# A change to a kernel

A Trainium2 kernel in raw Bass. Each change is traced through the code before it is run; then its result is given, and at the end why.

## The inputs

From the reference program:

~~~python
kernel_name = 'mk_decoder_postln_d4_seqx_r4_60b82e'
~~~

The reference program's inputs, by name, type and shape:

~~~text
x: float32 [8, 100, 256]
ctx_1024: float32 [8, 361, 256]
mask_SxS_bc0: bool [100, 100]
mask_Bx1xSxS2_ik0: int32 [8, 1, 100, 361]
L0_attn_Wq: float32 [256, 256]
L0_attn_Wk: float32 [256, 256]
L0_attn_Wv: float32 [256, 256]
L0_attn_Wo: float32 [256, 256]
L0_xattn_Wq: float32 [256, 256]
L0_xattn_bq: float32 [256]
L0_xattn_Wk: float32 [256, 256]
L0_xattn_bk: float32 [256]
L0_xattn_Wv: float32 [256, 256]
L0_xattn_bv: float32 [256]
L0_xattn_Wp: float32 [256, 256]
L0_xattn_bp: float32 [256]
L0_ffn_weight: float32 [256, 256]
L0_ffn_ln_gamma: float32 [256]
L0_ffn_ln_beta: float32 [256]
L1_attn_w_in: float32 [1024, 256]
L1_attn_w_conv: float32 [512, 1, 4]
L1_attn_w_xproj: float32 [96, 512]
L1_attn_w_dt: float32 [512, 64]
L1_attn_b_dt: float32 [512]
L1_attn_A_log: float32 [512, 16]
L1_attn_D: float32 [512]
L1_attn_w_out: float32 [256, 512]
L1_xattn_Wq: float32 [256, 1024]
L1_xattn_bq: float32 [1024]
L1_xattn_Wk: float32 [256, 1024]
L1_xattn_bk: float32 [1024]
L1_xattn_Wv: float32 [256, 1024]
L1_xattn_bv: float32 [1024]
L1_xattn_Wo: float32 [1024, 256]
L1_xattn_bo: float32 [256]
L1_ffn_wq: float32 [256, 256]
L1_ffn_wk: float32 [256, 256]
L1_ffn_wv: float32 [256, 256]
L1_ffn_wp: float32 [256, 256]
L1_ffn_wo: float32 [256, 256]
L1_ffn_ln1_g: float32 [256]
L1_ffn_ln1_b: float32 [256]
L1_ffn_ln2_g: float32 [256]
L1_ffn_ln2_b: float32 [256]
L1_ffn_sel_w: float32 [256, 32]
L1_ffn_keys: float32 [32, 256, 128]
L1_ffn_values: float32 [32, 128, 256]
L2_attn_norm_w: float32 [256]
L2_attn_Wq: float32 [256, 256]
L2_attn_Wk: float32 [256, 256]
L2_attn_Wv: float32 [256, 256]
L2_attn_Wbeta: float32 [8, 256]
L2_attn_bbeta: float32 [8]
L2_attn_Wig: float32 [8, 256]
L2_attn_big: float32 [8]
L2_attn_Wog: float32 [8, 256]
L2_attn_bog: float32 [8]
L2_attn_Wout: float32 [256, 256]
L2_attn_bout: float32 [256]
L2_xattn_Wq: float32 [256, 256]
L2_xattn_Wk: float32 [256, 256]
L2_xattn_Wv: float32 [256, 256]
L2_xattn_hist_W: float32 [256, 512]
L2_xattn_hist_b: float32 [512]
L2_xattn_hist_ln_g: float32 [512]
L2_xattn_hist_ln_b: float32 [512]
L2_xattn_ctx_W1: float32 [512, 128]
L2_xattn_ctx_b1: float32 [128]
L2_xattn_ctx_W2: float32 [128, 1]
L2_xattn_ctx_b2: float32 [1]
L2_xattn_kg_W1: float32 [512, 256]
L2_xattn_kg_b1: float32 [256]
L2_xattn_kg_ln_g: float32 [256]
L2_xattn_kg_ln_b: float32 [256]
L2_xattn_kg_W2: float32 [256, 144]
L2_xattn_kg_b2: float32 [144]
L2_xattn_proj_W: float32 [256, 256]
L2_xattn_proj_b: float32 [256]
L2_ffn_gate_w: float32 [15, 256]
L2_ffn_fc1_w: float32 [15, 512, 256]
L2_ffn_fc1_b: float32 [15, 512]
L2_ffn_geglu_mult: float32 [15, 256]
L2_ffn_fc2_w: float32 [15, 256, 256]
L2_ffn_fc2_b: float32 [15, 256]
L2_ffn_s_fc1_w: float32 [1024, 256]
L2_ffn_s_fc1_b: float32 [1024]
L2_ffn_s_geglu_mult: float32 [512]
L2_ffn_s_fc2_w: float32 [256, 512]
L2_ffn_s_fc2_b: float32 [256]
L3_attn_wqk: float32 [256, 256]
L3_attn_wov: float32 [256, 256]
L3_xattn_W_q: float32 [256, 256]
L3_xattn_W_k: float32 [256, 256]
L3_xattn_W_v: float32 [256, 256]
L3_xattn_W_o: float32 [256, 256]
L3_ffn_g_shared: float32 [256]
L3_ffn_W1_s: float32 [2, 256, 1024]
L3_ffn_b1_s: float32 [2, 1024]
L3_ffn_W2_s: float32 [2, 1024, 256]
L3_ffn_b2_s: float32 [2, 256]
L3_ffn_g_routed: float32 [256]
L3_ffn_W1_r: float32 [8, 256, 1024]
L3_ffn_b1_r: float32 [8, 1024]
L3_ffn_W2_r: float32 [8, 1024, 256]
L3_ffn_b2_r: float32 [8, 256]
L3_ffn_centroids: float32 [256, 8]
~~~

## The kernel

This version passes the check below. Parts that the changes do not touch are left out, as marked.

~~~python
from collections import namedtuple
from contextlib import ExitStack, contextmanager
import numpy as np
import concourse.bass as bass
import concourse.mybir as mybir
F32 = mybir.dt.float32
F32R = mybir.dt.float32r
I32 = mybir.dt.int32
U8 = mybir.dt.uint8
ALU = mybir.AluOpType
ACT = mybir.ActivationFunctionType
AX = mybir.AxisListType
B, S, D = 8, 100, 256
KEYS = 361
P = 128
KT = D // P
TOK = B * S
KROWS = 121
# ... lines 19 to 44 left out
NORM_SEMS = ["y_ready", "resid_ready", "stats_ready", "meanvar_ready", "vareps_ready", "rstd_ready",
             "xnew_ready", "xnew_turned", "x_stored", "affine_step"]
def norm_sum_vector(dve, st, s, y, x_b, bias, j=0):
# ... lines 48 to 55 left out
def norm_stats_vector(dve, st, s, j=0):
    dve.bn_stats(st.stats[:, j, :], st.resid[:, j, :]).then_inc(s.stats_ready, 1)
    dve.wait_ge(s.stats_ready, j + 1)
    dve.bn_aggr(st.meanvar[:, j, :], st.stats[:, j, :]).then_inc(s.meanvar_ready, 1)
def normalise_vector(dve, st, s, j=0, gain=None, shift=None):
# ... lines 61 to 71 left out
def rstd_pool(pool, st, s, j=0, eps=1e-5):
    pool.wait_ge(s.meanvar_ready, j + 1)
    pool.tensor_scalar(st.vareps[:, j:j + 1], st.meanvar[:, j, 1:2], eps, None, ALU.add).then_inc(s.vareps_ready, 1)
    pool.wait_ge(s.vareps_ready, j + 1)
    pool.tensor_tensor(st.rstd[:, j:j + 1], st.vareps[:, j:j + 1], st.minus_half[0:S, 0:1], ALU.pow).then_inc(s.rstd_ready, 1)
def store_pool(pool, st, s, x_b, j=0):
    pool.wait_ge(s.xnew_ready, j + 1)
    pool.tensor_copy(x_b, st.xnew[:, j, :]).then_inc(s.x_stored, 1)
def turn_tensor(pe, st, s, bank, j=0):
    pe.wait_ge(s.xnew_ready, j + 1)
    for k in range(KT):
        last = pe.transpose(st.ps[:, bank, k * S:(k + 1) * S], st.xnew[:, j, k * P:(k + 1) * P], st.ident[0:S, 0:S])
    last.then_inc(s.xnew_turned, 1)
def store_scalar(act, st, s, bank, xt_b, j=0):
# ... lines 86 to 88 left out
    def sb(n, shape):
        return ctx.enter_context(nc.sbuf_tensor(f"{name}_{n}", shape, F32))
    wide = State()
    wide.ps, wide.ident, wide.minus_half, wide.xnew = st.ps, st.ident, st.minus_half, st.X
    wide.resid = sb("all_resid", [S, B, D])
# ... lines 94 to 103 left out
def attention(nc, st, name, heads, hd, cross, w, bias=None, plus_one=False, mask=None, mask_dram=None,
              rope=None, xT=None, inner=None, bd=None, conv=None, per_turn=TURN):
# ... lines 106 to 119 left out
    bias = bias or {}
# ... lines 121 to 146 left out
        for i, (kind, part) in enumerate(parts):
            table[-1 if j == 0 else (j - 1) * groups + i * (groups - 1) // len(parts)].append((kind, j, part))
    through = [x for n in sorted(table) for x in table[n] if x[0] not in ("o", "norm")]
    place = {x: c for c, x in enumerate(through)}
    side_bank = lambda x: 6 + place[x] % 2
    with ExitStack() as ctx:
        def sb(n, shape, dt=F32):
            return ctx.enter_context(nc.sbuf_tensor(f"{name}_{n}", shape, dt))
        norm = st if per_turn == TURN else all_batches(nc, ctx, st, f"{name}_heads")
# ... lines 156 to 159 left out
        kT = sb("kT", [P, 2, nf, nk]) if not own else None
        nv = per_turn if width <= D else 2
        vals = sb("vals", [krows, nv, ktiles, width])
        probs = sb("probs", [S, n_probs, pg, nkp])
        probsT = sb("probsT", [krows, 2, pg * ktiles * S])
        nmax, rsum, rinv = sb("nmax", [S, per_turn, heads]), sb("rsum", [S, per_turn, heads]), sb("rinv", [S, per_turn, heads])
        o_sb, oT = sb("o_sb", [S, 2, width]), sb("oT", [P, 2, nf, S])
# ... lines 167 to 181 left out
            def _(pool):
                pool.memset(probs[:], 0.0).then_inc(s.buffers_cleared, 1)
                pool.memset(vals[:], 0.0).then_inc(s.buffers_cleared, 1)
                if conv:
                    pool.memset(sm[:], 0.0).then_inc(s.buffers_cleared, 1)
        sems = ["xcur_ready", "ctx_ready", "kern_ready", "side_ready", "side_copied0", "side_copied1", "q_rotated", "k_rotated", "rope_step",
                "q_spread", "scores_ready", "masked_ready", "max_ready", "exp_done", "probs_turned", "probsT_ready", "values_done",
                "rsum_ready", "rinv_ready", "o_ready", "mask_loaded", "mask_ready", "bd_loaded", "first_tap", "tap_done", "sm_ready",
                "pool_tap", "rows_dve", "summed", "x_summed", "bias_added"]
# ... lines 191 to 216 left out
            def x_b(j):
                return st.X[:, batch(j), :]
# ... lines 219 to 572 left out
def quad_attention(nc, st, name, w, bias=None, plus_one=False, rope=None, mask_dram=None):
    H, HD = 16, 16
    quads = B * QUADS
    T = 3
    rows = [min(KROWS, KEYS - t * KROWS) for t in range(T)]
    S_BANK, T_BANK, O_BANK, SIDE = 0, 4, 6, 7
    HALF = B // 2
    with ExitStack() as ctx:
        def sb(n, shape, dt=F32):
            return ctx.enter_context(nc.sbuf_tensor(f"{name}_{n}", shape, dt))
        norm = all_batches(nc, ctx, st, f"{name}_heads")
        q_pad = sb("q_pad", [P, 2, KT, B, S])
        kT = sb("kT", [P, 2, KT, KEYS])
        vals = sb("vals", [KROWS, 2, T, KT * PER_QUAD, 2 * 2, HD])
        probs = sb("probs", [S, 2, PER_QUAD, T * KROWS])
        probsT = sb("probsT", [KROWS, 2, PER_QUAD, T * S])
        nmax = sb("nmax", [S, 2, PER_QUAD])
        rsum, rinv = sb("rsum", [S, B, H]), sb("rinv", [S, B, H])
        r_sb, o_norm = sb("r_sb", [P, 2, KT * S]), sb("o_norm", [P, 2, KT * S])
        rinv_wide = sb("rinv_wide", [S, 2, D])
# ... lines 593 to 598 left out
        sems = ["vals_set", "probs_set", "shift_set", "x_biased",
                "q_ready", "q_copied", "k_ready", "k_copied", "v_ready", "v_copied",
                "scores_ready", "max_ready", "exp_done", "turned", "even_copied", "odd_copied", "values_done",
                "sums_ready", "inv_ready", "inv_widened", "inv_spread", "inv_copied", "o_ready", "y_added",
                "rk_ready", "rk_copied", "rope_step", "rq_ready", "q_cos", "q_sin", "q_sum", "mask_loaded0", "mask_loaded1", "mask_ready", "masked_ready"]
# ... lines 604 to 665 left out
                def _(sp):
                    for j in range(B):
                        if j >= 2:
                            sp.wait_ge(s.mask_ready, j - 1)
                        sp.dma_start(mask_i[:, j % 2, :], mask_dram[j]).then_inc((s.mask_loaded0, s.mask_loaded1)[j % 2], 16)
# ... lines 671 to 856 left out
                def copy_turned(h):
                    n, a = divmod(h, 2)
                    act.wait_ge(s.turned, 2 * h + 2)
                    if n >= 2:
                        act.wait_ge(s.values_done, n - 1)
                    act.activation(probsT[:, n % 2, 2 * a + 1, :], turned_tile(1), ACT.Copy).then_inc(s.odd_copied, 1)
# ... lines 863 to 946 left out
                def copy_turned(h):
                    n, a = divmod(h, 2)
                    dve.wait_ge(s.turned, 2 * h + 1)
                    if n >= 2:
                        dve.wait_ge(s.values_done, n - 1)
                    dve.tensor_copy(probsT[:, n % 2, 2 * a, :], turned_tile(0)).then_inc(s.even_copied, 1)
# ... lines 953 to 990 left out
def self_heads(nc, st, name, w, bias=None, mask=None, conv=None):
    H, HD = 16, 16
    G = PER_QUAD
    T_BANK, O_BANK, SIDE = 4, 6, 7
    HALF = B // 2
    with ExitStack() as ctx:
        def sb(n, shape, dt=F32):
            return ctx.enter_context(nc.sbuf_tensor(f"{name}_{n}", shape, dt))
        norm = all_batches(nc, ctx, st, f"{name}_heads")
        q_pad = sb("q_pad", [P, 2, KT, B, S])
        kT = sb("kT", [P, KT, B, S])
        vals = sb("vals", [S, 2, KT * G, 2 * 2, HD])
        s_sb = sb("s_sb", [S, 3, G, S])
        probs = sb("probs", [S, 3, G, S])
        probsT = sb("probsT", [S, 2, G, G * S])
        nmax = sb("nmax", [S, 3, G])
        rsum, rinv = sb("rsum", [S, B, H]), sb("rinv", [S, B, H])
        rinv_wide = sb("rinv_wide", [S, 2, D])
        r_sb, o_norm = sb("r_sb", [P, 2, KT * S]), sb("o_norm", [P, 2, KT * S])
        kept = sb("kept", [S, 3, G, S + 2]) if conv else None
        taps = sb("taps", [S, 2, H * 3 * TAP_PITCH]) if conv else None
        sems = ["vals_set", "kept_set", "x_biased", "q_ready", "q_even_copied", "q_odd_copied", "k_ready", "k_copied", "v_ready", "v_copied",
                "scores_ready", "masked_ready", "exp_done", "turned", "even_copied", "odd_copied", "values_done",
                "inv_ready", "inv_widened", "inv_spread", "inv_copied", "o_ready", "y_added",
                "kept_ready", "conv_ready", "taps_loaded0", "taps_loaded1"]
        with stage_sems(nc, sems + NORM_SEMS) as s, nc.Block() as block:
# ... lines 1017 to 1053 left out
                def _(sp):
                    for j in range(B):
                        if j >= 2:
                            sp.wait_ge(s.conv_ready, G * (j - 1))
                        sp.dma_start(taps[:, j % 2, :], conv.windows(j)).then_inc((s.taps_loaded0, s.taps_loaded1)[j % 2], 16)
# ... lines 1059 to 1074 left out
            def _(pe):
# ... lines 1076 to 1086 left out
                def on_the_side(kind, j, part=0):
# ... lines 1088 to 1105 left out
                def scores(j):
# ... lines 1107 to 1114 left out
                    for n in range(G):
                        m, par = divmod(n, 2)
                        for r in range(G):
                            group = slice(SLOT * r, SLOT * (r + 1))
                            last = pe.matmul(score_bank(r)[:, n, :], q_pad[group, par, m, j, :], kT[group, m, j, :], start=True, stop=True,
                                             tile_position=(SLOT * r, 0))
# ... lines 1121 to 1132 left out
                def turn(g):
# ... lines 1134 to 1142 left out
                def values(j):
# ... lines 1144 to 1194 left out
            def _(act):
# ... lines 1196 to 1200 left out
                def copy_out(kind, j, part=0):
# ... lines 1202 to 1211 left out
                def exponentials(g):
# ... lines 1213 to 1216 left out
                    for n in range(G):
                        hd = head(r, n)
                        last = act.activation(probs[:, g % 3, n, :], s_sb[:, g % 3, n, :], ACT.Exp, scale=-1.0, bias=nmax[:, g % 3, n:n + 1],
                                              accum_out=rsum[:, j, hd:hd + 1])
                    last.then_inc(s.exp_done, 1)
                def copy_turned(g):
                    j, r = divmod(g, G)
                    act.wait_ge(s.turned, g + 1)
                    if j >= 2:
                        act.wait_ge(s.values_done, j - 1)
                    act.activation(probsT[:, j % 2, r, :], turned_tile(g), ACT.Copy).then_inc(s.odd_copied, 1)
# ... lines 1228 to 1256 left out
            def _(dve):
# ... lines 1258 to 1278 left out
                def maxima(g):
# ... lines 1280 to 1290 left out
                def copy_turned(g):
                    j, r = divmod(g, G)
                    dve.wait_ge(s.turned, g + 1)
                    if j >= 2:
                        dve.wait_ge(s.values_done, j - 1)
                    dve.tensor_copy(probsT[:, j % 2, r, :], turned_tile(g)).then_inc(s.even_copied, 1)
                def inverses(j):
                    dve.wait_ge(s.exp_done, G * (j + 1))
                    dve.reciprocal(rinv[:, j, :], rsum[:, j, :]).then_inc(s.inv_ready, 1)
                def outputs(j):
                    dve.wait_ge(s.values_done, j + 1)
                    dve.wait_ge(s.inv_copied, j + 1)
                    dve.tensor_tensor(o_norm[:, j % 2, :], o_tile, r_sb[:, j % 2, :], ALU.mult).then_inc(s.o_ready, 1)
                def add_output(j):
                    dve.wait_ge(s.y_ready, j + 1)
                    if bias is not None:
                        dve.wait_ge(s.x_biased, j + 1)
                    dve.tensor_tensor(norm.resid[:, j, :], side[0:S, 0:D], x_b(j) if bias is None else norm.resid[:, j, :], ALU.add).then_inc(s.y_added, 1)
                    dve.wait_ge(s.y_added, j + 1)
# ... lines 1310 to 1312 left out
                for j in range(B + 2):
# ... lines 1314 to 1334 left out
                    if j >= 2:
                        normalise_vector(dve, norm, s, j - 2)
                    if j < B:
                        maxima(G * j + (2 if conv else 3))
                    if conv and 1 <= j <= B:
                        outputs(j - 1)
                    if j < B:
                        copy_turned(G * j)
                    if j + 1 < B:
                        copy_values(j + 1)
                    if conv and j < B:
# ... lines 1346 to 1351 stand in the diff
    wt = st.w["f2w"]
    with ExitStack() as ctx:
        def sb(n, shape, dt=F32):
            return ctx.enter_context(nc.sbuf_tensor(f"l0f_{n}", shape, dt))
        xq = sb("xq", [S, B, D])
        stats, mv = sb("stats", [S, B, 6]), sb("mv", [S, B, 2])
        vareps, rstd = sb("vareps", [S, B]), sb("rstd", [S, B])
        wabs, beta = sb("wabs", [P, 1]), sb("beta", [P, 4])
# ... lines 1360 to 1362 left out
        with stage_sems(nc, ["ones_set", "wabs_ready", "wsum_ready", "beta_step", "stats_done", "mv_done",
# ... lines 1364 to 1366 left out
            def _(pool):
# ... lines 1368 to 1371 left out
                pool.tensor_tensor(rstd[:], vareps[:], st.minus_half[0:S, :].to_broadcast([S, B]), ALU.pow).then_inc(s.rstd_done, 1)
# ... lines 1373 to 1375 left out
            def _(pe):
                pe.wait_ge(s.ones_set, 1)
                pe.wait_ge(s.wabs_ready, 1)
                pe.matmul(st.ps[:, 0, 0:1], ones[:], wabs[:], start=True, stop=True).then_inc(s.wsum_ready, 1)
            @block.vector
            def _(dve):
                dve.tensor_reduce(wabs[:], wt, AX.X, ALU.add, apply_absolute_value=True).then_inc(s.wabs_ready, 1)
                for b in range(B):
                    dve.bn_stats(stats[:, b, :], st.X[:, b, :]).then_inc(s.stats_done, 1)
# ... lines 1385 to 1392 left out
                dve.reciprocal(beta[:, 2:3], beta[:, 1:2]).then_inc(s.beta_step, 1)
# ... lines 1394 to 1404 left out
                dve.tensor_tensor(xq[:], xq[:], st.w["f2g"][0:S, :].unsqueeze(1).to_broadcast([S, B, D]), ALU.mult).then_inc(s.affine_done, 1)
                dve.wait_ge(s.affine_done, 1)
                dve.tensor_tensor(xq[:], xq[:], st.w["f2b"][0:S, :].unsqueeze(1).to_broadcast([S, B, D]), ALU.add).then_inc(s.affine_done, 1)
# ... lines 1408 to 1421 left out
            def _(pool):
                for j in range(B):
                    rstd_pool(pool, wide, s, j)
# ... lines 1425 to 1438 left out
            def _(act):
                for j in range(B):
                    act.wait_ge(s.xq_turned, j + 1)
                    act.activation(xqT[:, j], st.ps[:, j, 0:KT * S].rearrange("p (k t) -> p k t", k=KT), ACT.Copy).then_inc(s.xqT_ready, 1)
                for j in range(B):
                    store_scalar(act, wide, s, j, st.XT[:, :, j, :], j)
# ... lines 1445 to 1453 left out
def l1_attn(nc, st, dram):
    DIN, NS, R, TAPS = 512, 16, 64, 4
    M = DIN // P
    HALF = TOK // 2
# ... lines 1458 to 1464 left out
    with ExitStack() as ctx:
        def sb(n, shape, dt=F32):
            return ctx.enter_context(nc.sbuf_tensor(f"l1a_{n}", shape, dt))
# ... lines 1468 to 1471 left out
        with ExitStack() as ctx2:
            def sb2(n, shape, dt=F32):
                return ctx2.enter_context(nc.sbuf_tensor(f"l1a_{n}", shape, dt))
# ... lines 1475 to 1481 left out
                def _(pool):
                    pool.memset(hpad[:], 0.0).then_inc(s.hpad_zero, 1)
                    pool.wait_ge(s.a_done, 1)
                    pool.tensor_scalar(st.w["m_alog"], st.w["m_alog"], -1.0, None, ALU.mult).then_inc(s.a_negative, 1)
# ... lines 1486 to 1567 left out
        halves = lambda t: t[:].rearrange("p m (j t) -> p m j t", j=2)
        hs_h, gate_h, delta_h = halves(hs), halves(gate), halves(delta)
        rows_dram = nc.dram_tensor("l1a_rows_spilled", (2, NS, 2, HALF), F32).ap()
        with ExitStack() as ctx2:
            def sb2(n, shape):
                return ctx2.enter_context(nc.sbuf_tensor(f"l1a_{n}", shape, F32))
            BUFS, RING = 4, 4
            rows = sb2("rows", [P, RING, 2, HALF])
# ... lines 1576 to 1685 left out
            def _(pool):
                for j in range(B):
                    rstd_pool(pool, wide, s, j)
# ... lines 1689 to 1697 left out
            def _(act):
                for j in range(B):
                    store_scalar(act, wide, s, j, st.XT[:, :, j, :], j)
            @block.vector
            def _(dve):
                all_norms_vector(dve, wide, s, lambda j: norm_sum_vector(dve, wide, s, st.ps[0:S, j, 0:D], st.X[:, j, :], None, j))
GATE_SEMS = ["logits_ready", "score_ready", "score_step", "top_ready", "picked_ready", "left_ready", "gate_step",
             "gate_ready", "gate_turned", "gateT_stored", "first_loaded"]
class Gate:
    def __init__(self, nc, ctx, name, experts, top, ones_in_front, ones_behind, turns_per_gate=1):
        def sb(n, shape):
            return ctx.enter_context(nc.sbuf_tensor(f"{name}_{n}", shape, F32))
        self.experts, self.top, self.front = experts, top, ones_in_front
        self.marks = 8 - top
        self.width = ones_in_front + experts + ones_behind
        self.scores = sb("scores", [S, B, experts + self.marks])
# ... lines 1714 to 1760 left out
def experts(nc, st, name, kind, units, weights_in, gate, gate_row, inputs, b2):
    HALF = TOK // 2
# ... lines 1763 to 1770 left out
    with ExitStack() as ctx:
        def sb(n, shape, dt=F32):
            return ctx.enter_context(nc.sbuf_tensor(f"{name}_{n}", shape, dt))
# ... lines 1774 to 1782 left out
        sems = ["gates_stored", "weights_loaded0", "weights_loaded1", "gates_loaded0", "gates_loaded1", "biases_copied", "w1_cut", "w2_cut",
                "w1_split", "w2_split", "x_cut", "x_split", "g_ready", "h_ready", "gelu_done", "prod_done", "hg_gated", "hg_cut", "hg_ready",
                "y_done", "y_copied"]
# ... lines 1786 to 1792 left out
            def col(sl, i):
                return biases[sl][:, i:i + 1]
# ... lines 1795 to 1835 left out
                def _(pool):
                    for n, (_, x) in enumerate(inputs[1:], 1):
                        pool.wait_ge(s.x_cut, n + 1)
                        pool.wait_ge(s.x_split, n)
                        pool.tensor_tensor(x_low[n][:].bitcast(F32R), x, x_high[n][:], ALU.subtract).then_inc(s.x_split, 1)
# ... lines 1841 to 1974 left out
            def _(pool):
                for j in range(B):
                    rstd_pool(pool, wide, s, j)
# ... lines 1978 to 1986 left out
            def _(act):
                for j in range(B):
                    store_scalar(act, wide, s, j, st.XT[:, :, j, :], j)
            @block.vector
            def _(dve):
                all_norms_vector(dve, wide, s, lambda j: norm_sum_vector(dve, wide, s, st.ps[0:S, j, 0:D], st.X[:, j, :], None, j))
# ... lines 1993 to 1995 left out
        sb = lambda n, shape: ctx.enter_context(nc.sbuf_tensor(f"l2f_{n}", shape, F32))
        st.yT = sb("yT", [P, KT, TOK])
# ... lines 1998 to 2002 left out
            def _(sp):
                landing.sync_first(sp, s)
            @block.gpsimd
            def _(pool):
                gate.pool_marks(pool, s)
            @block.tensor
            def _(pe):
                gate.tensor_logits(pe, st, s, st.XT, st.w["f8gate"].rearrange("p (k e) -> p k e", k=KT))
                gate.tensor_turn(pe, st, s)
            @block.scalar
            def _(act):
                act.wait_ge(s.score_step, 2)
                act.activation(raw[:], raw[:], ACT.Exp).then_inc(s.exp_done, 1)
                gate.scalar_store(act, st, s)
# ... lines 2017 to 2045 left out
        sb = lambda n, shape: ctx.enter_context(nc.sbuf_tensor(f"l3f_{n}", shape, F32))
        st.yT = sb("yT", [P, KT, TOK])
# ... lines 2048 to 2052 left out
            def _(sp):
                landing.sync_first(sp, s)
            @block.gpsimd
            def _(pool):
                gate.pool_marks(pool, s)
            @block.tensor
            def _(pe):
                gate.tensor_logits(pe, st, s, st.XT, st.w["f11gate"].rearrange("p (k e) -> p k e", k=KT))
                gate.tensor_turn(pe, st, s)
            @block.scalar
            def _(act):
                act.wait_ge(s.logits_ready, 1)
                act.wait_ge(s.marks_set, 1)
                act.activation(gate.scores[:, :, 0:E], gate.logits(st), ACT.Sigmoid).then_inc(s.score_ready, 1)
                gate.scalar_store(act, st, s)
# ... lines 2068 to 2144 left out
                        def _(pool):
                            for j in range(B):
                                rstd_pool(pool, wide, s, j)
# ... lines 2148 to 2201 left out
                    def _(dve):
                        for n in range(0, TURN * pairs, 2):
                            copy_bd(dve, n)
# ... lines 2205 to 2217 left out
                    def _(act):
                        for n in range(1, TURN * pairs, 2):
                            copy_bd(act, n)
# ... lines 2221 to 2241 left out
            def _(sp):
                landing.sync_first(sp, s)
            @block.gpsimd
            def _(pool):
                gate.pool_marks(pool, s)
            @block.tensor
            def _(pe):
                gate.tensor_logits(pe, st, s, x2T, st.w["f5sel"].rearrange("p (k e) -> p k e", k=KT))
                gate.tensor_turn(pe, st, s)
            @block.scalar
            def _(act):
                act.wait_ge(s.logits_ready, 1)
                act.wait_ge(s.marks_set, 1)
                act.activation(gate.scores[:, :, 0:E], gate.logits(st), ACT.Sigmoid).then_inc(s.score_ready, 1)
                gate.scalar_store(act, st, s)
            @block.vector
            def _(dve):
                out, scores, left = gate.vector_pick(dve, s)
                dve.tensor_tensor(out, scores, left, ALU.subtract).then_inc(s.gate_ready, 1)
# ... lines 2261 to 2263 left out
def l2_attn(nc, st, dram):
    H, HD, EPS = 8, 32, 1e-6
# ... lines 2266 to 2273 left out
    with ExitStack() as ctx:
        def sb(n, shape):
            return ctx.enter_context(nc.sbuf_tensor(f"l2a_{n}", shape, F32))
# ... lines 2277 to 2286 left out
            def _(pool):
                pool.memset(beta_pad[:], 0.0).then_inc(s.first_zero, 1)
# ... lines 2289 to 2432 left out
def l2_xattn(nc, st, dram):
    H, C, TAPS, NT, EPS = 16, 512, 9, 3, 1e-5
# ... lines 2435 to 2439 left out
    rows = [min(KROWS, KEYS - t * KROWS) for t in range(NT)]
    LINE = (3 * H + 2) * TAP_PITCH
    scratch = nc.dram_tensor("l2x_taps_spread", (B, LINE), F32).ap()
    tap_rows = scratch.rearrange("b (i c) -> b i c", c=TAP_PITCH)[:, 0:3 * H, S - 2:S + 1]
    with ExitStack() as ctx:
        sb = lambda n, shape, dt=F32: ctx.enter_context(nc.sbuf_tensor(f"l2x_{n}", shape, dt))
        keep, mask_add = sb("keep", [S, S]), sb("mask_add", [S, S])
        with ExitStack() as ctx2:
            sb2 = lambda n, shape: ctx2.enter_context(nc.sbuf_tensor(f"l2x_{n}", shape, F32))
# ... lines 2449 to 2468 left out
                def _(pool):
                    pool.memset(zeros[:], 0.0).then_inc(s.zeros_set, 1)
                    pool.memset(hmv[:], 1.0).then_inc(s.buffers_set, 1)
                    pool.memset(pcol[:], 0.0).then_inc(s.buffers_set, 1)
            sems = ["cur_ready", "eh_ready", "eh_biased", "stats_done", "mv_done", "var_done", "hrstd_done", "eh_step", "eh_normed", "eh_done",
# ... lines 2474 to 2476 left out
            PAIR = 2
            pairs = [range(j, j + PAIR) for j in range(0, TURN, PAIR)]
# ... lines 2479 to 2597 left out
            sems = ["k1_ready", "kp_step", "kvar_done", "krstd_done", "kp_normed", "kp_done", "kp_turned", "kpT_done", "k2_ready", "kern_step",
# ... lines 2599 to 2608 left out
                def _(pool):
                    pool.wait_ge(s.kp_step, 3)
                    pool.tensor_scalar(kvar[:], kmv[:, 1:2], EPS, None, ALU.add).then_inc(s.kvar_done, 1)
                    pool.wait_ge(s.kvar_done, 1)
                    pool.tensor_tensor(krstd[:], kvar[:], st.minus_half[0:B, :], ALU.pow).then_inc(s.krstd_done, 1)
# ... lines 2614 to 2685 left out
def rope_of_16():
    inv = 1.0 / (10000.0 ** (np.arange(0, 16, 2, dtype=np.float32) / np.float32(16)))
# ... lines 2688 to 2696 left out
def rope_of_32():
    half = np.arange(P) % 16
    inv = (np.float32(1.0) / np.power(np.float32(10000.0), np.arange(16, dtype=np.float32) / np.float32(16))).astype(np.float32)
# ... lines 2700 to 2702 left out
def position_table():
    pos = np.arange(-(S - 1), S, dtype=np.float32)
    inv = (1.0 / np.power(np.float32(10000.0), np.arange(0, D, 2, dtype=np.float32) / np.float32(D))).astype(np.float32)
    ang = (pos[:, None] * inv[None, :]).astype(np.float32)
    return np.stack([np.sin(ang).T, np.cos(ang).T], 1).astype(np.float32).reshape(P, -1)
def rows_on_partitions(*parts):
    rows = np.concatenate(parts)
# ... lines 2710 to 2712 left out
def expert_units(a):
    keys, values = a["L1_ffn_keys"], a["L1_ffn_values"]
# ... lines 2715 to 2735 left out
def pack_plan():
    T = lambda n: (lambda a: k_major(a[n].T))
    N = lambda n: (lambda a: k_major(a[n]))
    col = lambda n: (lambda a: per_partition(a[n]))
    row = lambda n: (lambda a: on_all(a[n]))
# ... lines 2741 to 2743 left out
    plan[1] = [("a1q", 512, T("L0_xattn_Wq")), ("a1k", 512, T("L0_xattn_Wk")),
               ("a1v", 512, T("L0_xattn_Wv")), ("a1o", 512, T("L0_xattn_Wp")),
               ("a1bq", 2, col("L0_xattn_bq")),
               ("a1bk", 2, col("L0_xattn_bk")), ("a1bv", 256, row("L0_xattn_bv")), ("a1bo", 256, row("L0_xattn_bp"))]
    plan[2] = [("f2w", 512, N("L0_ffn_weight")), ("f2g", 256, row("L0_ffn_ln_gamma")), ("f2b", 256, row("L0_ffn_ln_beta"))]
    plan[3] = [("m_in", 2048, T("L1_attn_w_in")), ("m_conv", 16, lambda a: a["L1_attn_w_conv"].reshape(4, P, 4).transpose(1, 0, 2).reshape(P, 16)),
               ("m_xproj", 384, T("L1_attn_w_xproj")),
               ("m_dt", 512, lambda a: np.concatenate([a["L1_attn_w_dt"].T, np.zeros((64, 512), np.float32)])),
               ("m_bdt", 4, col("L1_attn_b_dt")),
               ("m_alog", 64, lambda a: a["L1_attn_A_log"].reshape(4, P, 16).transpose(1, 0, 2).reshape(P, 64)),
# ... lines 2754 to 2760 stand in the diff
               ("f5s2", 256, row("L1_ffn_ln2_b")), ("f5sel", 64, N("L1_ffn_sel_w"))]
    plan[6] = [("a6q", 512, T("L2_attn_Wq")), ("a6k", 512, T("L2_attn_Wk")), ("a6o", 512, T("L2_attn_Wout")),
               ("a6rq", 512, lambda a: k_major(swap_halves(a["L2_attn_Wq"].T, 8))), ("a6rk", 512, lambda a: k_major(swap_halves(a["L2_attn_Wk"].T, 8))),
               ("a6vg", 560, lambda a: k_major(np.concatenate([a[f"L2_attn_W{n}"] for n in ("v", "ig", "og", "beta")]).T)),
               ("a6bgates", 24, lambda a: on_all(np.concatenate([a[f"L2_attn_b{n}"] for n in ("ig", "og", "beta")]))),
               ("a6norm", 256, row("L2_attn_norm_w")), ("a6bo", 256, row("L2_attn_bout")),
               ("a6cos", S, lambda a: rope_of_32()[0]), ("a6sin", S, lambda a: rope_of_32()[1]),
               ("a6heads", P // 32, lambda a: (np.arange(P)[:, None] // 32 == np.arange(P // 32)[None, :]).astype(np.float32))]
    plan[7] = [("a7q", 512, N("L2_xattn_Wq")), ("a7k", 512, N("L2_xattn_Wk")), ("a7v", 512, N("L2_xattn_Wv")),
               ("a7o", 512, N("L2_xattn_proj_W")), ("a7bo", 256, row("L2_xattn_proj_b")), ("a7hw", 1024, N("L2_xattn_hist_W")),
# ... lines 2771 to 2800 left out
def program(nc, dram, out, stages):
    plan = pack_plan()
    st = State()
    with ExitStack() as ctx:
        def sb(n, shape, dt=F32):
            return ctx.enter_context(nc.sbuf_tensor(n, shape, dt))
# ... lines 2807 to 2822 left out
        for i in stages:
            at = 0
# ... lines 2825 to 2828 left out
        start_loaded = ctx.enter_context(nc.semaphore("start_loaded"))
        half_set = ctx.enter_context(nc.semaphore("half_set"))
        pack_loaded = {i: ctx.enter_context(nc.semaphore(f"pack{i}_loaded")) for i in packs}
        x_out = ctx.enter_context(nc.semaphore("x_out"))
        with nc.Block() as block:
            @block.sync
            def _(sp):
                sp.dma_start(st.X[:], dram["x_tokens"]).then_inc(start_loaded, 16)
                sp.dma_start(st.XT[:], dram["x_features"]).then_inc(start_loaded, 16)
                sp.dma_start(st.tables[:], dram["tables"]).then_inc(start_loaded, 16)
                sp.dma_start(packs[stages[0]], dram[f"pack{stages[0]}"]).then_inc(pack_loaded[stages[0]], 16)
                sp.dma_start(st.ctxT[:], dram["ctx_features"]).then_inc(start_loaded, 16)
                sp.wait_ge(start_loaded, 64)
            @block.gpsimd
            def _(pool):
                pool.memset(st.minus_half[:], -0.5).then_inc(half_set, 1)
# ... lines 2845 to 2847 left out
                def _(sp, n=n, i=i):
                    if n + 1 < len(stages):
                        nxt = stages[n + 1]
                        sp.dma_start(packs[nxt], dram[f"pack{nxt}"]).then_inc(pack_loaded[nxt], 16)
                    sp.wait_ge(pack_loaded[i], 16)
            STAGES[i](nc, st, dram)
        with nc.Block() as block:
            @block.sync
            def _(sp):
                sp.dma_start(out.rearrange("b t d -> t b d"), st.X[:]).then_inc(x_out, 16)
                sp.wait_ge(x_out, 16)
def weights(st, prefix):
    view = lambda n: st.w[prefix + n].rearrange("p (k n) -> p k n", k=KT) if prefix + n in st.w else None
    return Attention(q=view("q"), k=view("k"), v=view("v"), o=st.w[prefix + "o"].rearrange("p (m n) -> p m n", n=D))
def l0_attn(nc, st, dram):
    self_heads(nc, st, "l0a", weights(st, "a0"), mask=st.causal_high[0:S, :])
def l0_xattn(nc, st, dram):
    bias = {n: st.w["a1b" + n] for n in "qkvo"}
# ... lines 2866 to 2872 stand in the diff
    quad_attention(nc, st, "l3x", weights(st, "a10"), rope=rope, mask_dram=dram["key_mask"])
def scaled_query_bias(nc, st, prefix, scale):
    bq = st.w[prefix + "bq"]
    with stage_sems(nc, ["bias_scaled"]) as s, nc.Block() as block:
        @block.vector
        def _(dve):
            dve.tensor_scalar(bq, bq, scale, None, ALU.mult).then_inc(s.bias_scaled, 1)
# ... lines 2880 to 2894 left out
~~~

## The check

Each version is built for the chip and then run in the instruction-level simulator with its race detector on. The run must end, and the outputs must be finite and agree with the reference within bounds. A version can fail by a data race, a semaphore race, a deadlock, NaN or inf, wrong values, a read of memory that it has not written, or a refusal by the build. The simulator fills memory that was never written with NaN and refuses most reads of bytes that still belong to an earlier tile. The race detector takes semaphore waits and drains, with what follows from them, as order. Queue order serves between TensorE's matmuls and transposes, except in the row-tile case below; on another engine it does not order a compute instruction's write after an earlier compute instruction's read, whatever the distance. It also counts as data races, when nothing orders them, two engines on one PSUM bank and 32-partition quadrant, reads included; two matmuls from different row tiles of one tiling mode into one bank and quadrant; and two Pool instructions in which different Q7 cores both read or both write the same 16 partitions, the cores being counted from each operand's start partition. A wait on an engine's compute instruction covers its earlier compute instructions. Most reads of SBUF or PSUM bytes last written under another tensor's name are refused, padding included.

## Change 1, to the kernel above

~~~diff
--- before.py
+++ after.py
@@ -1346,6 +1346,292 @@
                         maxima(G * j + 3)
                     if not conv and 1 <= j <= B:
                         outputs(j - 1)
+def wide_heads(nc, st, name, w, bias):
+    H, HD, PAIRS, T = 16, 64, 8, 3
+    rows = [min(KROWS, KEYS - t * KROWS) for t in range(T)]
+    T_BANK, O_BANK, SIDE, SIDES = 2, 4, 5, 3
+    K_RING = 4
+    PER_HALF = PAIRS // 2
+    VW = PER_HALF * P
+    pairs = B * PAIRS
+    halves = 2 * B
+    items = {p: [[], [], []] for p in range(-3, pairs + 2 * PAIRS)}
+    for p in range(2, pairs):
+        items[p - 2][0].append(("k", p, 0))
+    for half in range(1, halves):
+        for t in range(T):
+            items[PER_HALF * half - 2 + t][1].append(("v", half, t))
+    for jj in range(1, B // 2):
+        for g in range(PER_HALF):
+            items[PAIRS * (2 * jj - 1) + 2 * g + 2][2].append(("q", jj, g))
+    for half in range(halves):
+        items[PER_HALF * (half + 1) + 2][1].append(("inv", half, 0))
+    for j in range(B):
+        items[PAIRS * (j + 1) + 4][2].append(("y", j, 0))
+        items[PAIRS * (j + 1) + 7][2].append(("turn_x", j, 0))
+    last_slot = max(p for p in items if any(items[p]))
+    front = [("k", 0, 0), ("q", 0, 0), ("k", 1, 0)] + [("v", 0, t) for t in range(T)] + [("q", 0, g) for g in range(1, PER_HALF)]
+    side_order = front + [x for p in range(last_slot + 1) for part in items[p] for x in part]
+    place = {x: c for c, x in enumerate(side_order)}
+    side_bank = lambda x: SIDE + place[x] % SIDES
+    with ExitStack() as ctx:
+        def sb(n, shape, dt=F32):
+            return ctx.enter_context(nc.sbuf_tensor(f"{name}_{n}", shape, dt))
+        norm = all_batches(nc, ctx, st, f"{name}_heads")
+        qT = sb("qT", [P, PAIRS, 2, S])
+        kT = sb("kT", [P, K_RING, KEYS])
+        vals = sb("vals", [KROWS, 2, T, VW])
+        probs = sb("probs", [S, 2, 2, T * KROWS])
+        probsT = sb("probsT", [KROWS, 2, 2, T * S])
+        nmax = sb("nmax", [S, 2, 2])
+        rsum, rinv = sb("rsum", [S, 2, H]), sb("rinv", [S, 2, H])
+        rinv_wide = sb("rinv_wide", [S, 2, VW])
+        o_sb, o_norm = sb("o_sb", [P, 2, PER_HALF * S]), sb("o_norm", [P, 2, PAIRS * S])
+        bias_rows = sb("bias_rows", [S, D])
+        sems = ["probs_set", "bias_made", "bias_ready", "x_biased", "q_ready", "q_copied", "k_ready", "k_copied", "v_ready", "v_copied",
+                "scores_ready", "max_ready", "exp_done", "turned", "even_copied", "odd_copied", "values_done", "o_copied",
+                "inv_ready", "inv_widened", "inv_spread", "o_ready", "y_added"]
+        with stage_sems(nc, sems + NORM_SEMS) as s, nc.Block() as block:
+            x_b = lambda j: st.X[:, j, :]
+            pair_tile = st.ps[0:S, 0:2, 0:KEYS]
+            turned_tile = lambda i: st.ps[0:KROWS, T_BANK + i, 0:T * S]
+            o_tile = st.ps[:, O_BANK, 0:PER_HALF * S]
+            def wait_side(pe, x):
+                if place[x] < SIDES:
+                    return
+                kind, n, part = side_order[place[x] - SIDES]
+                if kind == "q":
+                    pe.wait_ge(s.q_copied, PER_HALF * n + part + 1)
+                elif kind == "k":
+                    pe.wait_ge(s.k_copied, n + 1)
+                elif kind == "v":
+                    pe.wait_ge(s.v_copied, T * n + part + 1)
+                elif kind == "inv":
+                    pe.wait_ge(s.o_ready, n + 1)
+                elif kind == "y":
+                    pe.wait_ge(s.y_added, n + 1)
+                else:
+                    pe.wait_ge(s.x_stored, n + 1)
+            @block.gpsimd
+            def _(pool):
+                pool.memset(probs[:], 0.0).then_inc(s.probs_set, 1)
+                pool.wait_ge(s.bias_ready, 1)
+                for j in range(B):
+                    pool.tensor_tensor(norm.resid[:, j, :], x_b(j), bias_rows[:], ALU.add).then_inc(s.x_biased, 1)
+                for half in range(halves):
+                    j, u = divmod(half, 2)
+                    pool.wait_ge(s.inv_ready, half + 1)
+                    if half >= 2:
+                        pool.wait_ge(s.inv_spread, half - 1)
+                    pool.tensor_copy(rinv_wide[:, u, :].rearrange("q (h d) -> q h d", d=HD),
+                                     rinv[:, j % 2, u * PAIRS:(u + 1) * PAIRS].unsqueeze(2).to_broadcast([S, PAIRS, HD])).then_inc(s.inv_widened, 1)
+                    if u == 1 and j > 0:
+                        rstd_pool(pool, norm, s, j - 1)
+                rstd_pool(pool, norm, s, B - 1)
+            @block.tensor
+            def _(pe):
+                def on_the_side(x):
+                    kind, n, part = x
+                    bank = side_bank(x)
+                    wait_side(pe, x)
+                    if kind == "q":
+                        for i in range(2):
+                            m = 2 * part + i
+                            for k in range(KT):
+                                last = pe.matmul(st.ps[:, bank, 2 * i * S:2 * (i + 1) * S], w.q[:, k, m * P:(m + 1) * P], st.XT[:, k, 2 * n:2 * n + 2, :],
+                                                 start=(k == 0), stop=(k == KT - 1))
+                        last.then_inc(s.q_ready, 1)
+                    elif kind == "k":
+                        j, m = divmod(n, PAIRS)
+                        for k in range(KT):
+                            last = pe.matmul(st.ps[:, bank, 0:KEYS], w.k[:, k, m * P:(m + 1) * P], st.ctxT[:, j, k, :], start=(k == 0), stop=(k == KT - 1))
+                        last.then_inc(s.k_ready, 1)
+                    elif kind == "v":
+                        j, u = divmod(n, 2)
+                        at = slice(part * KROWS, part * KROWS + rows[part])
+                        for k in range(KT):
+                            last = pe.matmul(st.ps[0:rows[part], bank, 0:VW], st.ctxT[:, j, k, at], w.v[:, k, u * VW:(u + 1) * VW], start=(k == 0), stop=(k == KT - 1))
+                        last.then_inc(s.v_ready, 1)
+                    elif kind == "inv":
+                        pe.wait_ge(s.inv_widened, n + 1)
+                        for i in range(PER_HALF):
+                            last = pe.matmul(st.ps[:, bank, i * S:(i + 1) * S], rinv_wide[:, n % 2, i * P:(i + 1) * P], st.ident[0:S, 0:S], start=True, stop=True)
+                        last.then_inc(s.inv_spread, 1)
+                    elif kind == "y":
+                        pe.wait_ge(s.o_ready, 2 * n + 2)
+                        for m in range(PAIRS):
+                            last = pe.matmul(st.ps[0:S, bank, 0:D], o_norm[:, n % 2, m * S:(m + 1) * S], w.o[:, m, :], start=(m == 0), stop=(m == PAIRS - 1))
+                        last.then_inc(s.y_ready, 1)
+                    else:
+                        pe.wait_ge(s.xnew_ready, n + 1)
+                        for k in range(KT):
+                            last = pe.transpose(st.ps[:, bank, k * S:(k + 1) * S], st.X[:, n, k * P:(k + 1) * P], st.ident[0:S, 0:S])
+                        last.then_inc(s.xnew_turned, 1)
+                def scores(p):
+                    j, m = divmod(p, PAIRS)
+                    pe.wait_ge(s.k_copied, p + 1)
+                    pe.wait_ge(s.q_copied, PER_HALF * (j // 2) + m // 2 + 1)
+                    if p == 0:
+                        pe.wait_ge(s.bias_ready, 1)
+                    else:
+                        pe.wait_ge(s.exp_done, p)
+                    for i in range(2):
+                        group = slice(HD * i, HD * (i + 1))
+                        last = pe.matmul(pair_tile[:, i, :], qT[group, m, j % 2, :], kT[group, p % K_RING, :], start=True, stop=True, tile_position=(HD * i, 0))
+                    last.then_inc(s.scores_ready, 1)
+                def turn(p):
+                    pe.wait_ge(s.exp_done, p + 1)
+                    for i in range(2):
+                        if p > 0:
+                            pe.wait_ge((s.even_copied, s.odd_copied)[i], p)
+                        for t in range(T):
+                            last = pe.transpose(turned_tile(i)[:, t * S:(t + 1) * S], probs[:, p % 2, i, t * KROWS:(t + 1) * KROWS], st.ident[0:S, 0:S])
+                        last.then_inc(s.turned, 1)
+                def values(p):
+                    half, i = divmod(p, PER_HALF)
+                    pe.wait_ge(s.even_copied, p + 1)
+                    pe.wait_ge(s.odd_copied, p + 1)
+                    if i == 0:
+                        pe.wait_ge(s.v_copied, T * (half + 1))
+                        if half > 0:
+                            pe.wait_ge(s.o_copied, half)
+                    for t in range(T):
+                        for r in range(2):
+                            last = pe.matmul(o_tile[HD * r:HD * (r + 1), i * S:(i + 1) * S], vals[0:rows[t], half % 2, t, i * P + r * HD:i * P + (r + 1) * HD],
+                                             probsT[0:rows[t], p % 2, r, t * S:(t + 1) * S], start=(t == 0), stop=(t == T - 1), tile_position=(0, HD * r))
+                    last.then_inc(s.values_done, 1)
+                for x in front[:1]:
+                    on_the_side(x)
+                for m in range(PAIRS):
+                    last = pe.matmul(st.ps[0:S, 0, 0:D], bias["v"][:, m:m + 1].to_broadcast([P, S]), w.o[:, m, :], start=(m == 0), stop=(m == PAIRS - 1))
+                last.then_inc(s.bias_made, 1)
+                for x in front[1:]:
+                    on_the_side(x)
+                for p in range(last_slot + 1):
+                    if p < pairs:
+                        scores(p)
+                    for x in items[p][0]:
+                        on_the_side(x)
+                    if 0 <= p - 1 < pairs:
+                        turn(p - 1)
+                    for x in items[p][1]:
+                        on_the_side(x)
+                    if 0 <= p - 2 < pairs:
+                        values(p - 2)
+                    for x in items[p][2]:
+                        on_the_side(x)
+            @block.scalar
+            def _(act):
+                def copy_out(x):
+                    kind, n, part = x
+                    bank = side_bank(x)
+                    if kind == "k":
+                        j, m = divmod(n, PAIRS)
+                        act.wait_ge(s.k_ready, n + 1)
+                        if n >= K_RING:
+                            act.wait_ge(s.scores_ready, n - K_RING + 1)
+                        act.activation(kT[:, n % K_RING, :], st.ps[:, bank, 0:KEYS], ACT.Identity, bias=bias["k"][:, m:m + 1]).then_inc(s.k_copied, 1)
+                    elif kind == "turn_x":
+                        act.wait_ge(s.xnew_turned, n + 1)
+                        act.activation(st.XT[:, :, n, :], st.ps[:, bank, 0:KT * S].rearrange("p (k t) -> p k t", k=KT), ACT.Copy).then_inc(s.x_stored, 1)
+                def exponentials(p):
+                    j, m = divmod(p, PAIRS)
+                    act.wait_ge(s.max_ready, p + 1)
+                    if p == 0:
+                        act.wait_ge(s.probs_set, 1)
+                    if p >= 2:
+                        act.wait_ge(s.turned, 2 * (p - 1))
+                    for i in range(2):
+                        if m == 0 and i == 0 and j >= 2:
+                            act.wait_ge(s.inv_ready, 2 * (j - 1))
+                        last = act.activation(probs[:, p % 2, i, 0:KEYS], pair_tile[:, i, :], ACT.Exp, bias=nmax[:, p % 2, i:i + 1],
+                                              accum_out=rsum[:, j % 2, 2 * m + i:2 * m + i + 1])
+                    last.then_inc(s.exp_done, 1)
+                def copy_turned(p):
+                    act.wait_ge(s.turned, 2 * p + 2)
+                    if p >= 2:
+                        act.wait_ge(s.values_done, p - 1)
+                    act.activation(probsT[:, p % 2, 1, :], turned_tile(1), ACT.Copy).then_inc(s.odd_copied, 1)
+                def copy_outputs(half):
+                    act.wait_ge(s.values_done, PER_HALF * (half + 1))
+                    if half >= 2:
+                        act.wait_ge(s.o_ready, half - 1)
+                    act.activation(o_sb[:, half % 2, :], o_tile, ACT.Copy).then_inc(s.o_copied, 1)
+                for x in front:
+                    copy_out(x)
+                for p in range(last_slot + 1):
+                    if p < pairs:
+                        exponentials(p)
+                    for x in items[p][0]:
+                        copy_out(x)
+                    if 0 <= p - 1 < pairs:
+                        copy_turned(p - 1)
+                    if 0 <= p - 2 < pairs and (p - 2) % PER_HALF == PER_HALF - 1:
+                        copy_outputs((p - 2) // PER_HALF)
+                    for x in items[p][1] + items[p][2]:
+                        copy_out(x)
+            @block.vector
+            def _(dve):
+                def copy_out(x):
+                    kind, n, part = x
+                    bank = side_bank(x)
+                    if kind == "q":
+                        dve.wait_ge(s.q_ready, PER_HALF * n + part + 1)
+                        if n > 0:
+                            dve.wait_ge(s.scores_ready, PAIRS * (2 * n - 1) + 2 * part + 2)
+                        dve.scalar_tensor_tensor(qT[:, 2 * part:2 * part + 2, :, :].rearrange("p m b t -> p m (b t)"),
+                                                 st.ps[:, bank, 0:4 * S].rearrange("p (m t) -> p m t", m=2), 0.125,
+                                                 bias["q"][:, 2 * part:2 * part + 2].unsqueeze(2).to_broadcast([P, 2, 2 * S]),
+                                                 ALU.mult, ALU.add).then_inc(s.q_copied, 1)
+                    elif kind == "v":
+                        dve.wait_ge(s.v_ready, T * n + part + 1)
+                        if n >= 2:
+                            dve.wait_ge(s.values_done, PER_HALF * (n - 1))
+                        dve.tensor_copy(vals[0:rows[part], n % 2, part, :], st.ps[0:rows[part], bank, 0:VW]).then_inc(s.v_copied, 1)
+                    elif kind == "inv":
+                        dve.wait_ge(s.inv_spread, n + 1)
+                        dve.wait_ge(s.o_copied, n + 1)
+                        if n >= 4:
+                            dve.wait_ge(s.y_ready, n // 2 - 1)
+                        dve.tensor_tensor(o_norm[:, n // 2 % 2, n % 2 * PER_HALF * S:(n % 2 + 1) * PER_HALF * S], o_sb[:, n % 2, :],
+                                          st.ps[:, bank, 0:PER_HALF * S], ALU.mult).then_inc(s.o_ready, 1)
+                    elif kind == "y":
+                        dve.wait_ge(s.y_ready, n + 1)
+                        dve.wait_ge(s.x_biased, n + 1)
+                        dve.tensor_tensor(norm.resid[:, n, :], st.ps[0:S, bank, 0:D], norm.resid[:, n, :], ALU.add).then_inc(s.y_added, 1)
+                        dve.wait_ge(s.y_added, n + 1)
+                        norm_stats_vector(dve, norm, s, n)
+                def maxima(p):
+                    dve.wait_ge(s.scores_ready, p + 1)
+                    if p >= 2:
+                        dve.wait_ge(s.exp_done, p - 1)
+                    dve.tensor_reduce(nmax[:, p % 2, :], pair_tile, AX.X, ALU.max, negate=True).then_inc(s.max_ready, 1)
+                def copy_turned(p):
+                    dve.wait_ge(s.turned, 2 * p + 1)
+                    if p >= 2:
+                        dve.wait_ge(s.values_done, p - 1)
+                    dve.tensor_copy(probsT[:, p % 2, 0, :], turned_tile(0)).then_inc(s.even_copied, 1)
+                def inverses(half):
+                    j, u = divmod(half, 2)
+                    dve.wait_ge(s.exp_done, PER_HALF * (half + 1))
+                    if half >= 4:
+                        dve.wait_ge(s.inv_widened, half - 3)
+                    dve.reciprocal(rinv[:, j % 2, u * PAIRS:(u + 1) * PAIRS], rsum[:, j % 2, u * PAIRS:(u + 1) * PAIRS]).then_inc(s.inv_ready, 1)
+                dve.wait_ge(s.bias_made, 1)
+                dve.tensor_tensor(bias_rows[:], st.ps[0:S, 0, 0:D], bias["o"][0:S, :], ALU.add).then_inc(s.bias_ready, 1)
+                for x in front:
+                    copy_out(x)
+                for p in range(last_slot + 1):
+                    if p < pairs:
+                        maxima(p)
+                    if 0 <= p - 1 < pairs:
+                        copy_turned(p - 1)
+                        if (p - 1) % PER_HALF == PER_HALF - 1:
+                            inverses((p - 1) // PER_HALF)
+                    for x in items[p][1] + items[p][2]:
+                        copy_out(x)
+                    if p % PAIRS == 6 and p > PAIRS:
+                        normalise_vector(dve, norm, s, p // PAIRS - 1)
 def l0_ffn(nc, st, dram):
     QB, EPS, LN_EPS = 128.0, 1e-5, 1e-3
     ROUND = 12582912.0
@@ -2754,7 +3040,7 @@
                ("m_d", 4, col("L1_attn_D")), ("m_out", 1024, T("L1_attn_w_out"))]
     plan[4] = [("a4q", 2048, N("L1_xattn_Wq")), ("a4k", 2048, N("L1_xattn_Wk")), ("a4v", 2048, N("L1_xattn_Wv")),
                ("a4o", 2048, N("L1_xattn_Wo")), ("a4bq", 8, col("L1_xattn_bq")), ("a4bk", 8, col("L1_xattn_bk")),
-               ("a4bv", 1024, row("L1_xattn_bv")), ("a4bo", 256, row("L1_xattn_bo"))]
+               ("a4bv", 8, col("L1_xattn_bv")), ("a4bo", 256, row("L1_xattn_bo"))]
     plan[5] = [("f5q", 512, N("L1_ffn_wq")), ("f5k", 512, N("L1_ffn_wk")), ("f5v", 512, N("L1_ffn_wv")),
                ("f5o", 512, N("L1_ffn_wo")), ("f5p", 512, N("L1_ffn_wp")), ("f5pe", 2 * (2 * S - 1), lambda a: position_table()),
                ("f5g1", 256, row("L1_ffn_ln1_g")), ("f5s1", 256, row("L1_ffn_ln1_b")), ("f5g2", 256, row("L1_ffn_ln2_g")),
@@ -2866,7 +3152,7 @@
     quad_attention(nc, st, "l0x", weights(st, "a1"), bias=bias, plus_one=True)
 def l1_xattn(nc, st, dram):
     bias = scaled_query_bias(nc, st, "a4", 0.125)
-    attention(nc, st, "l1x", 16, 64, True, weights(st, "a4"), bias=bias)
+    wide_heads(nc, st, "l1x", weights(st, "a4"), bias)
 def l3_xattn(nc, st, dram):
     view = lambda n: st.w[n].rearrange("p (k n) -> p k n", k=KT)
     rope = Rotation(cos=st.w["a10cos"], sin=st.w["a10sin"], q=view("a10rq"), swap=st.w["a10swap"])
~~~

### Trace

1. The hunks in order.
- Hunk 1 adds `wide_heads`. SBUF tensors: qT, kT ring of 4, vals, probs, probsT, nmax, rsum, rinv, rinv_wide, o_sb, o_norm, bias_rows. PSUM banks: 0-1 scores, 2-3 transposes, 4 outputs, 5-7 side work. It also adds 23 semaphores plus NORM_SEMS.
- Hunk 2 makes `a4bv` a column pack of 8 instead of a row pack of 1024.
- Hunk 3 calls `wide_heads` from `l1_xattn`.

2. Schedule tables. k(p) sits in slot p-2, so k2 is in slot 0. v(half,t) sits in slot 4*half-2+t, so v(1,0) is in slot 2. q(1,g) sits in slots 10, 12, 14, 16. inv(half) sits in slot 4*(half+1)+2: 6, 10, 14, ..., 66. y(j) sits in slot 8(j+1)+4: 12, ..., 68. turn_x(j) sits in slots 15, ..., 71. The keys reach 79 and `last_slot` is 71, so no key is missing.

3. Side banks: can PE overwrite one that is still being read? The order is k0 (5), q00 (6), k1 (7), v00 (5), and so on. `wait_side` looks three items back and waits for that item's consumer count, for example `s.k_copied, n + 1` or `T * n + part + 1`. `side_order` is the order in which PE issues, part by part. The bank reuse is closed.

4. Bias path. `bias["v"][:, m:m + 1].to_broadcast([P, S])` gives 128 x 100, and `w.o[:, m, :]` is 128 x 256 for 8 values of m (2048/256). A column pack of 8 puts channel m*128+p on partition p, matching the k-major rows of Wo. Probabilities sum to 1 after the inverse, so bv@Wo may be added once. DVE reads bank 0 after `bias_made`, and `scores(0)` waits for `bias_ready`. This is correct. The visible lines of `scaled_query_bias` scale bq by 0.125, which agrees with `0.125` on the PSUM input.

5. Scores. Row tiles at 0 and 64 write banks 0 and 1 separately, so no bank is shared by different row tiles. 361 fp32 fit one bank. PE waits `exp_done, p` before reuse. `maxima` precedes exp through `max_ready`. probs slot p%2 is guarded by `turned, 2 * (p - 1)`: at p=2 it waits 2, which means both halves of pair 0 are transposed. The last two padding columns are zeroed by the memset, which exp awaits through `probs_set`.

6. qT has one copy per pair of batches. q(1,0) in slot 10 waits `scores_ready, 8*1+0+2` = 10, which covers pairs 8 and 9, the last readers of m=0,1 in batch 1. scores(16) waits q_copied 5. That is exact.

7. Values. Column tiles 0 and 64 share bank 4 but use different quadrants, and each does start, middle, stop in order. The Trainium skill's PSUM page says that the first flag clears only the bank over the quadrants written. An earlier i has already finished its sum when its bits clear. PE waits `o_copied, half` before the next half, and vals rows 0:119 are used for t=2. Sound.

8. Inverses. `inverses(half)` runs on DVE in slot p where p-1 = 4*half+3, so p = 4*half+4: inv_ready becomes 1 at slot 4, 2 at slot 8, 3 at slot 12, 4 at slot 16. Pool widens after each. PE inv(0) in slot 6 needs inv_widened 1, available from slot 4. inv(2) in slot 14 needs inv_widened 3, available from slot 12. No cycle lies here by itself.

9. Does Pool deliver rstd in time? The Pool loop waits `pool.wait_ge(s.inv_ready, half + 1)` and then, under `if u == 1 and j > 0:`, runs `rstd_pool(pool, norm, s, j - 1)`.
- half 0: j=0, u=0, no rstd.
- half 1: j=0, u=1, but j is not above 0, no rstd.
- half 2: j=1, u=0, no rstd.
- half 3: j=1, u=1, waits inv_ready 4, then rstd_pool(0).

So the first rstd_ready increment follows the fourth inv_ready.

10. When does DVE need it? `if p % PAIRS == 6 and p > PAIRS:` is first true at p=14, with argument 14//8-1 = 0, giving `normalise_vector(dve, norm, s, 0)`. Its lines are left out, but it is what consumes the reciprocal deviation, and NORM_SEMS carries `rstd_ready` with `rstd_pool` as its producer. A consumer of rstd on DVE has to wait for rstd_ready 1.

11. The order on DVE is slot 12: inverses(2), y(0), meanvar_ready 1; slot 14: normalise(0); slot 16: inverses(3). The fourth inv_ready comes two slots after the normalise in the same instruction stream. DVE at slot 14 waits for Pool's rstd_ready 1, while Pool at half 3 waits for inv_ready 4, which only DVE slot 16 produces. No other engine increments inv_ready, and all of DVE's remaining increments of it lie behind slot 14, so this is a cycle on every schedule. Batch 0's meanvar is ready at slot 12, so the data exists but Pool does not reach it.

12. Do the other engines release it? PE slot 15 has turn_x(0), waiting xnew_ready 1 from DVE, and PE stops there. ACT waits for max_ready 16 from DVE slot 15. Neither increments inv_ready. The cycle stands.

13. Could something fail before slot 14? kT ring: k(n) waits `scores_ready, n - 3`, so k4 waits for pair 0's scores. vals waits values_done 4 for half 2. o_sb waits o_ready half-1; o_norm's reuse starts only at n=4 with a wait on y_ready 1. rinv_wide waits inv_spread half-1. The residual add by Pool is awaited by `x_biased, n + 1` before y. The operand kinds are legal: no Pool instruction touches PSUM, and each DVE instruction takes at most one PSUM input. The [P,2,S] moving AP against a flat 200-column output holds matching counts. No earlier fault was found.

14. Weighing: the circular wait between DVE normalise(0) at slot 14 and Pool half 3 is certain if `normalise_vector` waits on rstd_ready, as its role requires. Were that hidden wait absent, a read of rstd before Pool has written it would result instead, which is unlikely. The forecast is a deadlock.

Verdict before the run: it deadlocks (chance of passing: 4 in 100).

### Result

The version deadlocked.

~~~text
DeadlockException: Deadlock detected!
simulate(): machine quiescent with 10 timeline(s) still parked — deadlock:
  Core 0: DVE waits for PL, PL waits for DVE.
  The program has branches, so an instruction said to be still to come may never run.
  Core 0: DVE is stuck at I-10343 (TensorScalarPtr, kernel.py:63): rstd_ready (Sem194) is 0 and must be >= 1. PL I-7347 (TensorTensor, kernel.py:76) would add 1, but comes 3 instructions after I-7342, where PL is stuck; 7 more instructions would add to it.
  Core 0: PL is stuck at I-7342 (EventSemaphore, just before kernel.py:1426): inv_ready (Sem122) is 3 and must be >= 4. DVE I-10360 (Reciprocal, kernel.py:1619) would add 1, but comes 11 instructions after I-10343, where DVE is stuck; 12 more instructions would add to it.
  Core 0: ACT is stuck at I-9636 (EventSemaphore, just before kernel.py:1547): max_ready (Sem129) is 15 and must be >= 16. DVE I-10346 (TensorReduce, kernel.py:1608) would add 1, but comes 2 instructions after I-10343, where DVE is stuck; 48 more instructions would add to it.
  Core 0: PE is stuck at I-7912 (Matmult, kernel.py:1468): xnew_ready (Sem193) is 0 and must be >= 1. DVE I-10343 (TensorScalarPtr, kernel.py:63) would add 1, but DVE is stuck at it; 7 more instructions would add to it.
  Core 0: SP is stuck at I-10936 (EventSemaphore): barrier_P
~~~

## Trying a fix

Step 11 found this cycle. DVE stands in `normalise_vector` with `rstd_ready` 0 of 1; Pool stands at half 3 with `inv_ready` 3 of 4. The test `u == 1` is at fault: `rstd_pool` must follow half `2 * j`, whose inverse DVE issues before that normalisation.

~~~diff
--- before.py
+++ after.py
@@ -1426,5 +1426,5 @@
                     pool.tensor_copy(rinv_wide[:, u, :].rearrange("q (h d) -> q h d", d=HD),
                                      rinv[:, j % 2, u * PAIRS:(u + 1) * PAIRS].unsqueeze(2).to_broadcast([S, PAIRS, HD])).then_inc(s.inv_widened, 1)
-                    if u == 1 and j > 0:
+                    if u == 0 and j > 0:
                         rstd_pool(pool, norm, s, j - 1)
                 rstd_pool(pool, norm, s, B - 1)
~~~

For batch j - 1, DVE issues inverses(2j) and the statistics in slot 8j + 4, then normalises in slot 8j + 6, so Pool can supply rstd in between. Half 2j + 1 is widened after those statistics, but PE first needs it in slot 8j + 10. The last batch keeps its call after the loop. No count or space changes. The risk is a fault in the slots after 14, which the deadlock kept from running. Chance of passing: 90 in 100.

The patched version passed the check.

The run confirms that the patched version ends within bounds and without a race or deadlock; it was not run on a chip. The patch cures the fault by moving `rstd_pool` to the even half, and adds no wait. Pool can widen half `2 * j + 1` only after `meanvar_ready` has reached `j`, as before the patch, since DVE issues that half's inverse after those statistics. The word "must" in the try is too strong: called between half `2 * j - 1` and the wait of half `2 * j`, `rstd_pool` would by the printed code meet no cycle either, since the statistics of batch j - 1 need no later half (not run).

## Why change 1 failed

The deciding rule comes from the code and the message: each engine's stream is in order, and each awaited increment lies behind the other engine's wait. Before the change, `l1_xattn` called `attention`, so this Pool loop did not exist. A chip would hang too (not run); the Trainium skill's page on debugging hangs names unsatisfiable semaphore waits as a cause.

The trace in hindsight. Steps 9 to 11 decided it, and they hold. Step 12's claims about PE and ACT also hold.

Step 10 rested on the left-out body of `normalise_vector`; the message settles that it waits for `rstd_ready`, so the alternative in step 14 falls away. Step 4 leaned partly on the left-out line of `scaled_query_bias`; the patched version, with the same line, supports its order and shapes. Step 13 found no earlier fault, and the run of the patched version shows none before or after slot 14.

To carry over. When a helper's work is placed in another engine's loop under a condition such as `u == 1`, compute the counts that loop must await before it, and check that none of those increments lies, directly or through a third engine, behind the consumer engine's own wait for the helper.
